# ScalarE step order in a software-pipelined conv plus quantised-FFN kernel: the one-time kernel-scale copies and the per-tile inverse-scale copy

A Trainium2 kernel in raw Bass, reviewed for correctness before it was run.

## The reference

~~~python
import numpy as np
import jax
import jax.numpy as jnp
def _softmax(x, axis=-1):
    return jax.nn.softmax(x, axis=axis)
def _gelu(x):
    return jax.nn.gelu(x, approximate=True)
def _silu(x):
    return jax.nn.silu(x)
def _sigmoid(x):
    return jax.nn.sigmoid(x)
def _layernorm(x, axis=-1, eps=1e-05):
    m = jnp.mean(x, axis=axis, keepdims=True)
    v = jnp.var(x, axis=axis, keepdims=True)
    return (x - m) / jnp.sqrt(v + eps)
def _scatter_add(tgt, idx, src, axis=0):
    return tgt.at[idx].add(src)
def _segment_sum(src, seg, n):
    return jax.ops.segment_sum(src, seg, n)
kernel_name = 'mk_adaln_ffn_d1_seqx_r4_39654d'
def setup_inputs(seed: int=0):
    np.random.seed(seed)
    _w = jnp.asarray
    def _rec_inputs():
        import jax
        import jax.numpy as jnp
        _rk = jax.random.key(seed)
        x = -0.000125 + 0.9999 * jax.random.normal(jax.random.fold_in(_rk, 1), (64, 64, 1024), jnp.float32)
        _lenS = 64 - jax.random.randint(jax.random.fold_in(_rk, 7), (64,), 0, max(1, 64 // 4) + 1, jnp.int32)
        _lenS2 = 64 - jax.random.randint(jax.random.fold_in(_rk, 8), (64,), 0, max(1, 64 // 4) + 1, jnp.int32)
        cond_128 = 0.0061147 + 1.02565 * jax.random.normal(jax.random.fold_in(_rk, 11), (64, 128), jnp.float32)
        fside_S_0 = -0.022604 + 0.987366 * jax.random.normal(jax.random.fold_in(_rk, 12), (64,), jnp.float32)
        return (x, cond_128, fside_S_0)
    x, cond_128, fside_S_0 = _rec_inputs()
    def _L0_cond_setup():
        import jax, jax.numpy as jnp
        import numpy as np
        from jax import lax
        N, C_IN, L = (32, 64, 1024)
        C_OUT, K, GROUPS = (64, 9, 4)
        C_DIM, PAD, STRIDE = (128, 4, 1)
        key = jax.random.key(seed)
        k1, k2, k3, k4, k5 = jax.random.split(key, 5)
        x = jax.random.normal(k1, (N, C_IN, L), dtype=jnp.float32)
        c = jax.random.normal(k2, (N, C_DIM), dtype=jnp.float32)
        weight = jax.random.normal(k3, (C_OUT, C_IN // GROUPS, K), dtype=jnp.float32)
        c_weight = jax.random.normal(k4, (C_OUT, C_DIM), dtype=jnp.float32)
        bias = jax.random.normal(k5, (C_OUT,), dtype=jnp.float32)
        return {'x': x, 'c': c, 'weight': weight, 'c_weight': c_weight, 'bias': bias}
    _L0_cond_all = _L0_cond_setup()
    _L0_cond_in = {k: v for k, v in _L0_cond_all.items() if k in ('weight', 'c_weight')}
    del _L0_cond_all
    def _L0_ffn_setup():
        import jax, jax.numpy as jnp
        import numpy as np
        def _fake_quant(x, bits, axis):
            bound = float(2 ** (bits - 1) - 1)
            absmax = jax.lax.stop_gradient(jnp.max(jnp.abs(x), axis=axis, keepdims=True))
            scale = absmax / bound
            scale = jnp.where(scale == 0.0, jnp.ones_like(scale), scale)
            s = x / scale
            clipped = jnp.clip(s, -bound, bound)
            rounded = clipped + jax.lax.stop_gradient(jnp.round(clipped) - clipped)
            return rounded * scale
        key = jax.random.key(seed)
        k1, k2, k3 = jax.random.split(key, 3)
        B, S, D, F = (4, 512, 1024, 1024)
        x = jax.random.normal(k1, (B, S, D), dtype=jnp.float32)
        kernel = jax.random.normal(k2, (D, F), dtype=jnp.float32) / np.sqrt(D)
        bias = jax.random.normal(k3, (F,), dtype=jnp.float32) * 0.01
        return {'x': x, 'kernel': kernel, 'bias': bias}
    _L0_ffn_all = _L0_ffn_setup()
    _L0_ffn_in = {k: v for k, v in _L0_ffn_all.items() if k in ('kernel', 'bias')}
    del _L0_ffn_all
    return {'x': x, 'cond_128': cond_128, 'fside_S_0': fside_S_0, 'L0_cond_weight': _L0_cond_in['weight'], 'L0_cond_c_weight': _L0_cond_in['c_weight'], 'L0_ffn_kernel': _L0_ffn_in['kernel'], 'L0_ffn_bias': _L0_ffn_in['bias']}
def reference(x, cond_128, fside_S_0, L0_cond_weight, L0_cond_c_weight, L0_ffn_kernel, L0_ffn_bias):
    import jax
    import jax.numpy as jnp
    def _L0_cond_ref(x, c, weight, c_weight, bias):
        import jax, jax.numpy as jnp
        import numpy as np
        from jax import lax
        N, C_IN, L = (32, 64, 1024)
        C_OUT, K, GROUPS = (64, 9, 4)
        C_DIM, PAD, STRIDE = (128, 4, 1)
        out = lax.conv_general_dilated(x, weight, window_strides=(STRIDE,), padding=[(PAD, PAD)], dimension_numbers=('NCH', 'OIH', 'NCH'), feature_group_count=GROUPS)
        ctx = jnp.einsum('nd,od->no', c, c_weight)
        out = out + ctx[:, :, None] + bias[None, :, None]
        return out
    def _L0_ffn_ref(x, kernel, bias):
        import jax, jax.numpy as jnp
        import numpy as np
        def _fake_quant(x, bits, axis):
            bound = float(2 ** (bits - 1) - 1)
            absmax = jax.lax.stop_gradient(jnp.max(jnp.abs(x), axis=axis, keepdims=True))
            scale = absmax / bound
            scale = jnp.where(scale == 0.0, jnp.ones_like(scale), scale)
            s = x / scale
            clipped = jnp.clip(s, -bound, bound)
            rounded = clipped + jax.lax.stop_gradient(jnp.round(clipped) - clipped)
            return rounded * scale
        xq = _fake_quant(x, bits=8, axis=-1)
        kq = _fake_quant(kernel, bits=8, axis=0)
        y = jnp.einsum('bsd,df->bsf', xq, kq)
        bq16 = _fake_quant(bias, bits=16, axis=-1)
        y = y + bq16[None, None, :]
        out = _fake_quant(y, bits=8, axis=-1)
        return out
    x = x + _L0_ffn_ref(_L0_cond_ref(x, cond_128, L0_cond_weight, L0_cond_c_weight, fside_S_0), L0_ffn_kernel, L0_ffn_bias)
    return x
_drawn_inputs = setup_inputs
def setup_inputs(seed=0):
    import zlib
    import numpy as np
    out = dict(_drawn_inputs(seed))
    spreads = {}
    factors = {'L0_ffn_bias': 52.705}
    for name, (base, spread) in spreads.items():
        noise = np.random.default_rng([zlib.crc32(name.encode()), seed]).standard_normal(out[name].shape)
        drawn = base * np.exp(spread * noise) if base else spread * noise
        out[name] = jnp.asarray(drawn.astype(out[name].dtype))
    for name, factor in factors.items():
        out[name] = (out[name] * factor).astype(out[name].dtype)
    return out
~~~

## The kernel before

This version deadlocked:

~~~text
DeadlockException: Deadlock detected!
simulate(): machine quiescent with 46 timeline(s) still parked — deadlock:
  core 0 I-1376: parked on SemWait { wait: SyncWait { sync_type: semaphore, id: 139, ant_name: Some("col_turned"), wait_mode: sem_ge_imm, wait_value: Some(1), wait_reg: None }, receive_overhead_ns: 7 }
  core 0 I-1378: parked on DeviceAcquire { device: Engine { engine: DVE, component: WAIT_STAGE }, role: OTHER, parts: DeviceParts { mask: 65535, mode: 0 } }
  core 0 I-1380: parked on DeviceAcquire { device: Engine { engine: DVE, component: WAIT_STAGE }, role: OTHER, parts: DeviceParts { mask: 65535, mode: 0 } }
  core 0 I-1382: parked on DeviceAcquire { device: Engine { engine: DVE, component: WAIT_STAGE }, role: OTHER, parts: DeviceParts { mask: 65535, mode: 0 } }
  core 0 I-1383: parked on DeviceAcquire { device: Engine { engine: DVE, component: WAIT_STAGE }, role: OTHER, parts: DeviceParts { mask: 65535, mode: 0 } }
  core 0 I-1385: parked on DeviceAcquire { device: Engine { engine: DVE, component: WAIT_STAGE }, role: OTHER, parts: DeviceParts { mask: 65535, mode: 0 } }
  core 0 I-1387: parked on DeviceAcquire { device: Engine { engine: DVE, component: WAIT_STAGE }, role: OTHER, parts: DeviceParts { mask: 65535, mode: 0 } }
  core 0 I-179: parked on SemWait { wait: SyncWait { sync_type: semaphore, id: 135, ant_name: Some("hi_made"), wait_mode: sem_ge_imm, wait_value: Some(4), wait_reg: None }, receive_overhead_ns: 8 }
[cut]
~~~

~~~python
from contextlib import ExitStack
import concourse.bass as bass
from concourse import mybir
ALU = mybir.AluOpType
ACT = mybir.ActivationFunctionType
F32 = mybir.dt.float32
F32R = mybir.dt.float32r
BF16 = mybir.dt.bfloat16
I16 = mybir.dt.int16
AX_X = mybir.AxisListType.X
P = 128
N, C, L = 64, 64, 1024
GROUPS, TAPS, C_DIM = 4, 9, 128
CG = C // GROUPS
Q = P // CG
BLOCKS = L // Q
WIN = BLOCKS + 1
PAD = TAPS // 2
TILES = N * C // P
NG = 2 * GROUPS
F = 1024
HALF = 512
PARTS = 3
CK = PARTS * TILES
TINY = 2.0 ** -126
LAG = 4
UNROLL = 2
def build(nc, xw, xr, wt, cond_t, cw_t, cond_bias, ker, bias, out):
    with ExitStack() as ctx:
        def sb(name, shape, dt):
            return ctx.enter_context(nc.sbuf_tensor(name, shape, dt))
        def ps(name, shape):
            return ctx.enter_context(nc.psum_tensor(name, shape, F32))
        def sem(name):
            return ctx.enter_context(nc.semaphore(name))
        ident = sb("ident", [P, P], F32)
        zeros = sb("zeros", [P, P], F32)
        select = sb("select", [CK, TILES], BF16)
        w_raw = sb("w_raw", [P, 2, Q, GROUPS, CG], F32)
        w_hi = sb("w_hi", [P, 2, GROUPS, Q, CG], F32R)
        w_lo = sb("w_lo", [P, 2, GROUPS, Q, CG], F32R)
        condt = sb("condt", [C_DIM, N], F32)
        cond3 = sb("cond3", [C_DIM, 2, PARTS, TILES], F32)
        cwt = sb("cwt", [C_DIM, C], F32)
        cbias = sb("cbias", [CK, C], F32)
        ctx_f = sb("ctx_f", [CK, 2, C], F32)
        ctx_rest = sb("ctx_rest", [CK, 2, 2, C], F32)
        ctx_part = sb("ctx_part", [CK, PARTS, 2, C], BF16)
        ctx3 = sb("ctx3", [CK, 2, C], BF16)
        k_raw = sb("k_raw", [P, Q, F], F32)
        k_max = sb("k_max", [P, F], F32)
        k_maxt = sb("k_maxt", [P, Q], F32)
        k_scale = sb("k_scale", [P, Q], F32)
        k_inv = sb("k_inv", [P, Q], F32)
        k_scale_b = sb("k_scale_b", [P, F], F32)
        k_inv_b = sb("k_inv_b", [P, F], F32)
        k_int = sb("k_int", [P, 2, F], I16)
        kq = sb("kq", [P, Q, F], BF16)
        b_row = sb("b_row", [P, F], F32)
        b_stat = sb("b_stat", [P, 4], F32)
        b_int = sb("b_int", [P, F], I16)
        bq = sb("bq", [P, F], F32)
        xwin = sb("xwin", [P, 2, NG * WIN], F32)
        x_hi = sb("x_hi", [P, 2, NG * WIN], F32R)
        x_lo = sb("x_lo", [P, 2, NG * WIN], F32R)
        col_max = sb("col_max", [P, P], F32)
        row_max = sb("row_max", [P, 2], F32)
        row_scale = sb("row_scale", [P, 2], F32)
        row_inv = sb("row_inv", [P, 2], F32)
        inv_b = sb("inv_b", [P, P], F32)
        a_int = sb("a_int", [P, Q, P], I16)
        a_t = sb("a_t", [P, 2, Q, P], BF16)
        y = sb("y", [P, 2, F], F32)
        y_max = sb("y_max", [P, 2], F32)
        y_scale = sb("y_scale", [P, 2], F32)
        y_inv = sb("y_inv", [P, 2], F32)
        y_int = sb("y_int", [P, F], I16)
        xrow = sb("xrow", [P, 2, F], F32)
        o_sb = sb("o_sb", [P, 2, F], F32)
        conv_ps = ps("conv_ps", [P, 2, 2, HALF])
        dense_ps = ps("dense_ps", [P, 2, HALF])
        colt_ps = ps("colt_ps", [P, HALF])
        invb_ps = ps("invb_ps", [P, HALF])
        s = {name: sem(name) for name in (
            "w_in", "cond_in", "k_in", "b_in", "w_zero", "ident_zero", "ident_made", "select_made",
            "cond_made", "ctx_mm", "ctx_sum", "ctx_p1", "ctx_r1", "ctx_p2", "ctx_r2", "ctx_p3", "ctx_made",
            "w_hi_made", "w_made", "k_max_made", "k_turned", "k_maxt_made", "k_scale_made",
            "k_inv_made", "k_scale_spread", "k_scale_copied", "k_inv_spread", "k_inv_copied",
            "k_rounded", "k_made", "b_max_made", "b_scale_made", "b_inv_made", "b_rounded", "b_made",
            "hi_made", "lo_made", "conv_made", "col_max_made", "col_turned", "row_max_made",
            "row_scale_made", "row_inv_made", "inv_spread", "inv_copied", "a_rounded", "a_made",
            "dense_made", "scaled", "biased", "y_max_made", "y_scale_made", "y_inv_made",
            "y_rounded", "y_dequantised", "summed")}
        xwin_in = [sem("xwin_in0"), sem("xwin_in1")]
        xrow_in = [sem("xrow_in0"), sem("xrow_in1")]
        stored = [sem("stored0"), sem("stored1")]
        block = ctx.enter_context(nc.Block())
        def wait(eng, name, value):
            if isinstance(value, int) and value <= 0:
                return
            eng.wait_ge(s[name] if isinstance(name, str) else name, value)
        def steps(eng, step, first, last):
            lo = LAG + UNROLL
            hi = TILES - UNROLL
            for k in range(first, lo):
                step(k, k % UNROLL, k // UNROLL)
            with eng.Fori(lo // UNROLL, hi // UNROLL) as pair:
                for par in range(UNROLL):
                    step(pair * UNROLL + par, par, pair)
            for k in range(hi, last):
                step(k, k % UNROLL, k // UNROLL)
        def there(t):
            return not isinstance(t, int) or 0 <= t < TILES
        def transfers(pair, par, ahead):
            return pair + (par + ahead) // UNROLL + 1
        @block.sync
        def _(sp):
            for ns in range(2):
                sp.dma_start(xwin[:, ns, :], xw[ns]).then_inc(xwin_in[ns], 16)
            for part in range(4):
                sp.dma_start(k_raw[:, 2 * part:2 * part + 2, :],
                             ker.rearrange("(b q) f -> b q f", q=Q)[:, 2 * part:2 * part + 2, :]
                             ).then_inc(s["k_in"], 16)
            def step(k, par, pair):
                if there(k + 2):
                    wait(sp, "lo_made", k + 1)
                    sp.dma_start(xwin[:, par, :], xw[k + 2]).then_inc(xwin_in[par], 16)
                if there(k - 2):
                    wait(sp, "summed", k - 3)
                    sp.dma_start(xrow[:, par, :], xr[k - 2]).then_inc(xrow_in[par], 16)
                if there(k - 5):
                    wait(sp, "summed", k - 4)
                    sp.dma_start(out[k - 5], o_sb[:, 1 - par, :]).then_inc(stored[1 - par], 16)
            steps(sp, step, 0, TILES + LAG + 1)
            for par in range(2):
                sp.wait_ge(stored[par], 16 * (TILES // 2))
        @block.gpsimd
        def _(pool):
            pool.memset(w_raw[:], 0.0).then_inc(s["w_zero"], 1)
            pool.memset(zeros[:], 0.0).then_inc(s["ident_zero"], 1)
            pool.wait_ge(s["ident_zero"], 1)
            pool.affine_select(out=ident[:], in_=zeros[:], compare_op=ALU.not_equal, fill=1.0,
                               base=0, pattern=[[-1, P]], channel_multiplier=1
                               ).then_inc(s["ident_made"], 1)
            def step(k, par, pair):
                t = k + 1
                if there(t):
                    wait(pool, "hi_made", t + 1)
                    wait(pool, "conv_made", t - 1)
                    pool.tensor_tensor(x_lo[:, 1 - par, :], xwin[:, 1 - par, :],
                                       x_hi[:, 1 - par, :].bitcast(F32), ALU.subtract
                                       ).then_inc(s["lo_made"], 1)
                for t, h, p in ((k - 3, 1, 1 - par), (k - 2, 0, par)):
                    if h == 0 and there(k - 4):
                        wait(pool, "y_dequantised", k - 3)
                        wait(pool, xrow_in[par], 16 * transfers(pair, par, -4))
                        pool.tensor_tensor(o_sb[:, par, :], o_sb[:, par, :], xrow[:, par, :],
                                           ALU.add).then_inc(s["summed"], 1)
                    if there(t):
                        wait(pool, "b_made", 1)
                        wait(pool, "scaled", 2 * t + h + 1)
                        hs = slice(h * HALF, (h + 1) * HALF)
                        pool.tensor_tensor(y[:, p, hs], y[:, p, hs], bq[:, hs], ALU.add
                                           ).then_inc(s["biased"], 1)
            steps(pool, step, -1, TILES + LAG)
        @block.scalar
        def _(act):
            act.dma_start(condt[:], cond_t).then_inc(s["cond_in"], 16)
            act.dma_start(cwt[:], cw_t).then_inc(s["cond_in"], 16)
            act.dma_start(cbias[:], cond_bias.partition_broadcast(CK)).then_inc(s["cond_in"], 16)
            act.wait_ge(s["w_zero"], 1)
            for w in range(2 * Q):
                q0, q1 = max(0, w - TAPS + 1), min(Q - 1, w)
                k0 = TAPS - 1 - w + q0
                act.dma_start(w_raw[(w % Q) * CG:(w % Q + 1) * CG, w // Q, q0:q1 + 1],
                              wt[:, k0:k0 + q1 - q0 + 1]).then_inc(s["w_in"], 16)
            act.dma_start(b_row[:], bias.partition_broadcast(P)).then_inc(s["b_in"], 16)
            def hi_part(t, p, nth):
                wait(act, xwin_in[p], 16 * nth)
                wait(act, "conv_made", t - 1)
                act.copy(x_hi[:, p, :], xwin[:, p, :]).then_inc(s["hi_made"], 1)
            hi_part(0, 0, 1)
            act.wait_ge(s["w_in"], 16 * 2 * Q)
            for ch in range(2):
                act.copy(w_hi[:, ch], w_raw[:, ch].rearrange("p q g o -> p g q o")
                         ).then_inc(s["w_hi_made"], 1)
            hi_part(1, 1, 1)
            act.wait_ge(s["b_inv_made"], 1)
            act.activation(b_int[:], b_row[:], ACT.Copy, scale=b_stat[:, 2:3]
                           ).then_inc(s["b_rounded"], 1)
            act.wait_ge(s["b_rounded"], 1)
            act.activation(bq[:], b_int[:], ACT.Copy, scale=b_stat[:, 1:2]
                           ).then_inc(s["b_made"], 1)
            def step(k, par, pair):
                t = k + 1
                if there(t) and not (isinstance(t, int) and t < 2):
                    hi_part(t, 1 - par, transfers(pair, par, 1))
                t = k - 4
                if there(t):
                    wait(act, "y_inv_made", t + 1)
                    act.activation(y_int[:], y[:, par, :], ACT.Copy, scale=y_inv[:, par:par + 1]
                                   ).then_inc(s["y_rounded"], 1)
                    wait(act, stored[par], 16 * (transfers(pair, par, -4) - 1))
                    wait(act, "y_rounded", t + 1)
                    act.activation(o_sb[:, par, :], y_int[:], ACT.Copy,
                                   scale=y_scale[:, par:par + 1]).then_inc(s["y_dequantised"], 1)
                t = k - 1
                if there(t):
                    wait(act, "inv_spread", t + 1)
                    wait(act, "a_rounded", t)
                    act.copy(inv_b[:], invb_ps[:, 0:P]).then_inc(s["inv_copied"], 1)
                if isinstance(k, int) and k == 1:
                    act.wait_ge(s["k_scale_spread"], 1)
                    act.copy(k_scale_b[:], dense_ps[:].rearrange("p h f -> p (h f)")
                             ).then_inc(s["k_scale_copied"], 1)
                    act.wait_ge(s["k_inv_spread"], 1)
                    act.copy(k_inv_b[:], dense_ps[:].rearrange("p h f -> p (h f)")
                             ).then_inc(s["k_inv_copied"], 1)
            steps(act, step, 0, TILES + LAG)
        @block.tensor
        def _(pe):
            pe.wait_ge(s["cond_made"], 1)
            for ns in range(2):
                mm = pe.matmul(colt_ps[0:CK, ns * C:(ns + 1) * C],
                               cond3[:, ns].rearrange("d p t -> d (p t)"), cwt[:],
                               start=True, stop=True)
            mm.then_inc(s["ctx_mm"], 1)
            def conv(t, p):
                wait(pe, "lo_made", t + 1)
                wait(pe, "a_rounded", t - 1)
                for ns in range(2):
                    bank = conv_ps[:, p, ns, :]
                    pe.matmul(bank, select[:, bass.ds(t, 1)].to_broadcast([CK, P]),
                              ctx3[:, ns].rearrange("k (g o) -> k g o", g=GROUPS).unsqueeze(2)
                              .to_broadcast([CK, GROUPS, Q, CG]),
                              start=True, stop=False, skip_group_check=True)
                    for g in range(GROUPS):
                        for ch in range(2):
                            at = (ns * GROUPS + g) * WIN + ch
                            hi, lo = x_hi[:, p, at:at + BLOCKS], x_lo[:, p, at:at + BLOCKS]
                            for x, w in ((lo, w_hi), (hi, w_lo), (hi, w_hi)):
                                mm = pe.matmul(bank[:, g * P:(g + 1) * P], x,
                                               w[:, ch, g].rearrange("p q o -> p (q o)"),
                                               start=False, stop=False, skip_group_check=True)
                mm.then_inc(s["conv_made"], 1)
            def turn_max(t):
                wait(pe, "col_max_made", t + 1)
                wait(pe, "row_max_made", t)
                pe.transpose(colt_ps[:, 0:P], col_max[:], ident[:]).then_inc(s["col_turned"], 1)
            def spread_inv(t, p):
                wait(pe, "row_inv_made", t + 1)
                wait(pe, "inv_copied", t)
                pe.matmul(invb_ps[:, 0:P], row_inv[:, p:p + 1].to_broadcast([P, P]), ident[:],
                          start=True, stop=True).then_inc(s["inv_spread"], 1)
            def dense(t, p, h):
                if h == 0:
                    wait(pe, "a_made", t + 1)
                wait(pe, "scaled", 2 * t - 1 + h)
                for q in range(Q):
                    mm = pe.matmul(dense_ps[:, h, :], a_t[:, p, q, :],
                                   kq[:, q, h * HALF:(h + 1) * HALF],
                                   start=(q == 0), stop=(q == Q - 1))
                mm.then_inc(s["dense_made"], 1)
            def kernel_scales():
                pe.wait_ge(s["k_max_made"], 1)
                flat = dense_ps[:].rearrange("p h f -> p (h f)")
                for j in range(F // P):
                    mm = pe.transpose(flat[:, j * P:(j + 1) * P], k_max[:, j * P:(j + 1) * P],
                                      ident[:])
                mm.then_inc(s["k_turned"], 1)
                for src, ready, done in ((k_scale, "k_inv_made", "k_scale_spread"),
                                         (k_inv, "k_scale_copied", "k_inv_spread")):
                    pe.wait_ge(s[ready], 1)
                    for j in range(F // P):
                        mm = pe.matmul(flat[:, j * P:(j + 1) * P],
                                       src[:, j:j + 1].to_broadcast([P, P]), ident[:],
                                       start=True, stop=True)
                    mm.then_inc(s[done], 1)
                pe.wait_ge(s["k_inv_copied"], 1)
            pe.wait_ge(s["ident_made"], 1)
            pe.wait_ge(s["w_made"], 1)
            pe.wait_ge(s["ctx_made"], 1)
            def step(k, par, pair):
                if there(k):
                    conv(k, par)
                if isinstance(k, int) and k == 1:
                    kernel_scales()
                if there(k - 1):
                    turn_max(k - 1)
                    spread_inv(k - 1, 1 - par)
                if isinstance(k, int) and k == 2:
                    pe.wait_ge(s["k_made"], Q)
                if there(k - 2):
                    dense(k - 2, par, 0)
                    dense(k - 2, par, 1)
            steps(pe, step, 0, TILES + LAG)
        @block.vector
        def _(dve):
            dve.wait_ge(s["cond_in"], 48)
            dve.tensor_copy(cond3[:], condt[:].rearrange("d (t n) -> d n t", n=2).unsqueeze(2)
                            .to_broadcast([C_DIM, 2, PARTS, TILES])).then_inc(s["cond_made"], 1)
            dve.wait_ge(s["ident_made"], 1)
            for part in range(PARTS):
                rows = slice(part * TILES, (part + 1) * TILES)
                dve.tensor_copy(select[rows, :], ident[rows, rows]).then_inc(s["select_made"], 1)
            dve.wait_ge(s["ctx_mm"], 1)
            dve.tensor_tensor(ctx_f[:], colt_ps[0:CK, 0:2 * C].rearrange("k (n c) -> k n c", n=2),
                              cbias[:].unsqueeze(1).to_broadcast([CK, 2, C]), ALU.add
                              ).then_inc(s["ctx_sum"], 1)
            dve.wait_ge(s["ctx_sum"], 1)
            dve.tensor_copy(ctx_part[:, 0], ctx_f[:]).then_inc(s["ctx_p1"], 1)
            dve.wait_ge(s["ctx_p1"], 1)
            dve.tensor_tensor(ctx_rest[:, 0], ctx_f[:], ctx_part[:, 0], ALU.subtract
                              ).then_inc(s["ctx_r1"], 1)
            dve.wait_ge(s["ctx_r1"], 1)
            dve.tensor_copy(ctx_part[:, 1], ctx_rest[:, 0]).then_inc(s["ctx_p2"], 1)
            dve.wait_ge(s["ctx_p2"], 1)
            dve.tensor_tensor(ctx_rest[:, 1], ctx_rest[:, 0], ctx_part[:, 1], ALU.subtract
                              ).then_inc(s["ctx_r2"], 1)
            dve.wait_ge(s["ctx_r2"], 1)
            dve.tensor_copy(ctx_part[:, 2], ctx_rest[:, 1]).then_inc(s["ctx_p3"], 1)
            dve.wait_ge(s["ctx_p3"], 1)
            dve.wait_ge(s["select_made"], PARTS)
            for part in range(PARTS):
                rows = slice(part * TILES, (part + 1) * TILES)
                ins = dve.tensor_copy(ctx3[rows], ctx_part[rows, part])
            ins.then_inc(s["ctx_made"], 1)
            dve.wait_ge(s["w_hi_made"], 2)
            for ch in range(2):
                ins = dve.tensor_tensor(w_lo[:, ch], w_raw[:, ch].rearrange("p q g o -> p g q o"),
                                        w_hi[:, ch].bitcast(F32), ALU.subtract)
            ins.then_inc(s["w_made"], 1)
            dve.wait_ge(s["b_in"], 16)
            dve.tensor_reduce(b_stat[:, 0:1], b_row[:], AX_X, ALU.max, apply_absolute_value=True
                              ).then_inc(s["b_max_made"], 1)
            dve.wait_ge(s["b_max_made"], 1)
            dve.tensor_scalar(b_stat[:, 1:2], b_stat[:, 0:1], 1.0 / 32767, TINY, ALU.mult, ALU.max
                              ).then_inc(s["b_scale_made"], 1)
            dve.wait_ge(s["b_scale_made"], 1)
            dve.reciprocal(b_stat[:, 2:3], b_stat[:, 1:2]).then_inc(s["b_inv_made"], 1)
            def kernel_quant():
                dve.wait_ge(s["k_in"], 64)
                dve.tensor_reduce(k_max[:], k_raw[:].rearrange("p q f -> p f q"), AX_X, ALU.max,
                                  apply_absolute_value=True).then_inc(s["k_max_made"], 1)
                dve.wait_ge(s["k_turned"], 1)
                dve.tensor_reduce(k_maxt[:], dense_ps[:].rearrange("p h (j b) -> p (h j) b", b=P),
                                  AX_X, ALU.max).then_inc(s["k_maxt_made"], 1)
                dve.wait_ge(s["k_maxt_made"], 1)
                dve.tensor_scalar(k_scale[:], k_maxt[:], 1.0 / 127, TINY, ALU.mult, ALU.max
                                  ).then_inc(s["k_scale_made"], 1)
                dve.wait_ge(s["k_scale_made"], 1)
                dve.reciprocal(k_inv[:], k_scale[:]).then_inc(s["k_inv_made"], 1)
            def kernel_round():
                dve.wait_ge(s["k_inv_copied"], 1)
                for q in range(Q):
                    dve.tensor_tensor(k_int[:, q % 2], k_raw[:, q], k_inv_b[:], ALU.mult
                                      ).then_inc(s["k_rounded"], 1)
                    dve.wait_ge(s["k_rounded"], q + 1)
                    dve.tensor_copy(kq[:, q], k_int[:, q % 2]).then_inc(s["k_made"], 1)
            def step(k, par, pair):
                t = k - 1
                if there(t):
                    wait(dve, "conv_made", t + 1)
                    wait(dve, "col_turned", t)
                    for ns in range(2):
                        ins = dve.tensor_reduce(
                            col_max[:, ns * C:(ns + 1) * C].rearrange("b (g o) -> b g o", g=GROUPS),
                            conv_ps[:, 1 - par, ns, :].rearrange("b (g q o) -> b g o q", q=Q, o=CG),
                            AX_X, ALU.max, apply_absolute_value=True)
                    ins.then_inc(s["col_max_made"], 1)
                if there(k - 3):
                    scale_half(k - 3, 1 - par, 1)
                if there(t):
                    p = 1 - par
                    wait(dve, "col_turned", t + 1)
                    dve.tensor_reduce(row_max[:, p:p + 1], colt_ps[:, 0:P], AX_X, ALU.max
                                      ).then_inc(s["row_max_made"], 1)
                    wait(dve, "row_max_made", t + 1)
                    dve.tensor_scalar(row_scale[:, p:p + 1], row_max[:, p:p + 1], 1.0 / 127, TINY,
                                      ALU.mult, ALU.max).then_inc(s["row_scale_made"], 1)
                    wait(dve, "row_scale_made", t + 1)
                    wait(dve, "inv_spread", t - 1)
                    dve.reciprocal(row_inv[:, p:p + 1], row_scale[:, p:p + 1]
                                   ).then_inc(s["row_inv_made"], 1)
                if isinstance(k, int) and k == 2:
                    kernel_round()
                if there(t):
                    wait(dve, "inv_copied", t + 1)
                    inv = inv_b[:].rearrange("b (n g o) -> b n g o", n=2, g=GROUPS)
                    for ns in range(2):
                        ins = dve.tensor_tensor(
                            a_int[:].rearrange("b q (n g o) -> b n g q o", n=2, g=GROUPS)[:, ns],
                            conv_ps[:, 1 - par, ns, :].rearrange("b (g q o) -> b g q o", q=Q, o=CG),
                            inv[:, ns].unsqueeze(2).to_broadcast([P, GROUPS, Q, CG]), ALU.mult)
                    ins.then_inc(s["a_rounded"], 1)
                    wait(dve, "a_rounded", t + 1)
                    wait(dve, "dense_made", 2 * t - 2)
                    dve.tensor_copy(a_t[:, 1 - par], a_int[:]).then_inc(s["a_made"], 1)
                if there(k - 2):
                    scale_half(k - 2, par, 0)
                t = k - 3
                if there(t):
                    p = 1 - par
                    wait(dve, "biased", 2 * t + 2)
                    dve.tensor_reduce(y_max[:, p:p + 1], y[:, p, :], AX_X, ALU.max,
                                      apply_absolute_value=True).then_inc(s["y_max_made"], 1)
                    wait(dve, "y_max_made", t + 1)
                    wait(dve, "y_dequantised", t - 1)
                    dve.tensor_scalar(y_scale[:, p:p + 1], y_max[:, p:p + 1], 1.0 / 127, TINY,
                                      ALU.mult, ALU.max).then_inc(s["y_scale_made"], 1)
                    wait(dve, "y_scale_made", t + 1)
                    dve.reciprocal(y_inv[:, p:p + 1], y_scale[:, p:p + 1]
                                   ).then_inc(s["y_inv_made"], 1)
            def scale_half(t, p, h):
                wait(dve, "dense_made", 2 * t + h + 1)
                wait(dve, "y_rounded", t - 1)
                if isinstance(t, int) and t == 0:
                    dve.wait_ge(s["k_scale_copied"], 1)
                hs = slice(h * HALF, (h + 1) * HALF)
                dve.scalar_tensor_tensor(out=y[:, p, hs], in0=dense_ps[:, h, :],
                                         scalar=row_scale[:, p:p + 1], in1=k_scale_b[:, hs],
                                         op0=ALU.mult, op1=ALU.mult).then_inc(s["scaled"], 1)
            kernel_quant()
            steps(dve, step, 0, TILES + LAG)
def kernel(x, cond_128, fside_S_0, L0_cond_weight, L0_cond_c_weight, L0_ffn_kernel, L0_ffn_bias):
    import numpy as np
    import concourse.bacc as bacc
    from concourse.bass_utils import run_bass_kernel_spmd
    x = np.ascontiguousarray(x)
    padded = np.pad(x, ((0, 0), (0, 0), (PAD, PAD)))
    windows = padded.reshape(TILES, 2, GROUPS, CG, WIN, Q).transpose(0, 5, 3, 1, 2, 4)
    taps = np.asarray(L0_cond_weight).reshape(GROUPS, CG, CG, TAPS)[..., ::-1].transpose(2, 3, 0, 1)
    arrays = {
        "x_windows": windows.reshape(TILES, P, NG * WIN),
        "x_rows": x.reshape(TILES, P, L),
        "taps": taps,
        "cond_t": np.asarray(cond_128).T,
        "c_weight_t": np.asarray(L0_cond_c_weight).T,
        "cond_bias": np.asarray(fside_S_0),
        "ffn_kernel": np.asarray(L0_ffn_kernel),
        "ffn_bias": np.asarray(L0_ffn_bias),
    }
    arrays = {k: np.ascontiguousarray(v) for k, v in arrays.items()}
    nc = bacc.Bacc("TRN2", target_bir_lowering=False, num_devices=1)
    args = [nc.dram_tensor(k, v.shape, mybir.dt.from_np(v.dtype), kind="ExternalInput").ap()
            for k, v in arrays.items()]
    out = nc.dram_tensor("out", (TILES, P, F), F32, kind="ExternalOutput").ap()
    build(nc, *args, out)
    got = run_bass_kernel_spmd(nc, [arrays], core_ids=[0])
    return got.results[0]["out"].reshape(N, C, F)
~~~

## The change

The kernel runs a grouped 1-D convolution with conditioning, an 8-bit fake-quantised dense layer, output requantisation and a residual add over 32 tiles, with five engines in a hand-synchronised pipeline. The edit reorders ScalarE's `step`. At `k == 1` the two copies that evacuate the broadcast kernel scales from `dense_ps` now come before the copy of tile 0's inverse row scales. ScalarE thereby consumes TensorE's results in the order TensorE produces them, with `kernel_scales()` ahead of `turn_max` and `spread_inv`.

~~~diff
--- before.py
+++ after.py
@@ -203,20 +203,20 @@
                     wait(act, stored[par], 16 * (transfers(pair, par, -4) - 1))
                     wait(act, "y_rounded", t + 1)
                     act.activation(o_sb[:, par, :], y_int[:], ACT.Copy,
                                    scale=y_scale[:, par:par + 1]).then_inc(s["y_dequantised"], 1)
-                t = k - 1
-                if there(t):
-                    wait(act, "inv_spread", t + 1)
-                    wait(act, "a_rounded", t)
-                    act.copy(inv_b[:], invb_ps[:, 0:P]).then_inc(s["inv_copied"], 1)
                 if isinstance(k, int) and k == 1:
                     act.wait_ge(s["k_scale_spread"], 1)
                     act.copy(k_scale_b[:], dense_ps[:].rearrange("p h f -> p (h f)")
                              ).then_inc(s["k_scale_copied"], 1)
                     act.wait_ge(s["k_inv_spread"], 1)
                     act.copy(k_inv_b[:], dense_ps[:].rearrange("p h f -> p (h f)")
                              ).then_inc(s["k_inv_copied"], 1)
+                t = k - 1
+                if there(t):
+                    wait(act, "inv_spread", t + 1)
+                    wait(act, "a_rounded", t)
+                    act.copy(inv_b[:], invb_ps[:, 0:P]).then_inc(s["inv_copied"], 1)
             steps(act, step, 0, TILES + LAG)
         @block.tensor
         def _(pe):
             pe.wait_ge(s["cond_made"], 1)
~~~

## The check

The check is the build for the chip, then a run in the instruction-level simulator with its race detector on. The run must end, and the outputs must be finite and agree with the reference within bounds. The ways it can end:

A. it passes
B. a data race: two accesses to the same memory (SBUF, PSUM or DRAM) that nothing orders, a PSUM bank conflict among them
C. a semaphore race: a wait that different increments can meet, or an increment or clear that is not ordered with a wait and can change what the wait sees
D. deadlock or hang: instructions wait on each other for ever, whether the build finds the cycle, the simulator stops, or the run times out
E. NaN or inf turns up in an output or on the way
F. wrong values: finite, but they differ from the reference by more than the check allows
G. a read of memory that was never written or still holds another tile's data, or an access out of bounds
H. the build refuses the kernel: no space, an operand or instruction that the hardware rules do not allow, or a check of the builder such as low-precision accumulation
I. the chip stops the program with an error

## The review, before the run

**Ordering at k = 1 (highest risk).** TensorE runs `conv(1)`, `kernel_scales()`, `turn_max(0)`, `spread_inv(0)`. `kernel_scales` blocks on `k_scale_copied` and `k_inv_copied`, both from ScalarE. In the old order ScalarE first waited for `inv_spread` ≥ 1, which TensorE issues only afterwards; that was the cycle.

ScalarE now does `hi_part(2)`, which needs `conv_made` ≥ 1 and `xwin_in[0]` ≥ 32, both reachable. It then does the two scale copies, then the wait on `inv_spread`. VectorE's `kernel_quant()` needs `k_turned`, which needs `conv(0)` and `conv(1)`, hence `lo_made` 2 and `hi_made` 2. ScalarE supplies `hi_made` 2 before its steps, and GpSimd then supplies `lo_made` 2.

**k = 2.** TensorE waits `k_made` ≥ 8 after `spread_inv(1)`. VectorE runs `kernel_round()` after `row_inv` and before waiting `inv_copied` ≥ 2, so neither holds the other. `k_inv_copied` is already up.

**Steady state, step k.**
- TensorE `conv(k)` needs `a_rounded` k-1 (VectorE step k-1) and `lo_made` k+1 (GpSimd step k-1).
- `dense(k-2)` needs `a_made` k-1 and `scaled` 2k-5 and 2k-4. The last comes from `scale_half(k-3, 1-par, 1)`, which VectorE issues before waiting on this step's `col_turned`.
- GpSimd adds the bias of (k-3, 1) before waiting on `y_dequantised` k-3, so VectorE's `biased` 2k-4 is reachable.
- ScalarE's `stored[par]` wait concerns tile k-6. Sync stores it at step k-1, after GpSimd's step k-1 sum.

Each dependency goes to an earlier step or an earlier place in the same step. No cycle remains.

**Counts.** Loop trips cover k = 6..29, where every `there()` is truly in range. `transfers(pair, par, 1)` equals t//2+1. `transfers(pair, par, -4)-1` equals t//2, which is 0 for tiles 0 and 1 and 16/16 from k = 6. The final `stored` wait is 256 = 16 × 16 stores per slot. Successive DMAs on one `xwin_in`, `xrow_in` or `stored` semaphore are separated by `lo_made`, `summed` or the `stored` wait, so no partial increments mix. `k_in`, `cond_in` and `w_in` are waited at their totals.

**Buffer reuse.**
- `x_hi`, `x_lo`: `conv_made` t-1 covers tile t-2. Safe.
- `conv_ps`: `a_rounded` t-1. `colt_ps`: `row_max_made` t. `invb_ps`: `inv_copied` t. `dense_ps` bank h: `scaled`. The tensors use 4+2+1+1 = 8 banks, and every engine handover of a bank is ordered.
- `dense_ps` during setup: `k_inv_made`, `k_scale_copied` and `k_inv_copied` separate each write from the previous reader.
- `inv_b`: `a_rounded` t. `a_t`: `dense_made` 2t-2. `y`: `y_rounded` t-1. `y_scale`, `y_inv`: `y_dequantised` t-1. `row_inv`: `inv_spread` t-1. `o_sb`: `stored`. All correct.
- Same-engine read-after-write, which the Trainium skill's "VectorE: DVE Perf Modes" page says needs a semaphore, is waited (`row_scale_made`, `a_rounded`, `y_rounded`, `k_rounded`).

**Least trusted place.** `y_int` has one buffer. Tile t+1's write follows tile t's read on ScalarE. In steady state `y_inv_made` passes through VectorE's wait on `inv_copied`, which orders them. In the last steps only the engine's in-order execution does. A read followed by a later write on a FIFO engine should be accepted.

**Layouts.** Window w = ch·8+q against tap w-q' matches `k0`. Output column (g q o) matches the reduce and multiply views. l = 8b+q matches the kernel's `(b q)` rows. The three bf16 context parts are summed through `select`. The open group (`stop=False`) starts with a full-bank `start=True`, and the earlier run already read it.

**Numerics.** Quantised integers are exact in bf16, and 1024·127² = 16.5M is below 2^24. The hi/lo split keeps the convolution near fp32. Multiplying by a reciprocal instead of dividing can flip a rare rounding by one step. Rounding relies on the fp32-to-int16 conversion being to nearest.

**Build.** The earlier version built and simulated to k = 1; only existing instructions moved.

Chances: A 0.79, B 0.06, C 0.02, D 0.04, E 0.01, F 0.05, G 0.01, H 0.01, I 0.01.

Forecast: A

## The result

The version failed with a data race.

~~~text
RaceCondition: Single-core race (core 0)
WRITE(y_int) without proper synchronization with prior op READ(y_int) which is Activation instruction #150, but this WRITE is only synchronized with Activation instructions through #149.
Prior Instruction I-485 : ACT Activation wait:S[y_rounded]>=30 out=[dt.float32@o_sb_set+1024:[[2048, 128], [1, 1024]]] in=[dt.int16@y_int_set:[[1024, 128], [1, 1024]], 0, dt.float32@y_scale_set+1:[[2, 128], [1, 1]], 0] func=ActivationFunctionType.Copy  update:S[y_dequantised]++1
Current Instruction I-487 : ACT Activation wait:S[y_inv_made]>=31 out=[dt.int16@y_int_set:[[1024, 128], [1, 1024]]] in=[dt.float32@y_set:[[2048, 128], [1, 1024]], 0, dt.float32@y_inv_set:[[2, 128], [1, 1]], 0] func=ActivationFunctionType.Copy  update:S[y_rounded]++1
~~~

## The repair

A later version passed the same check. Against the failing version:

~~~diff
--- before.py
+++ after.py
@@ -74,7 +74,7 @@
         y_max = sb("y_max", [P, 2], F32)
         y_scale = sb("y_scale", [P, 2], F32)
         y_inv = sb("y_inv", [P, 2], F32)
-        y_int = sb("y_int", [P, F], I16)
+        y_int = sb("y_int", [P, 2, F], I16)
         xrow = sb("xrow", [P, 2, F], F32)
         o_sb = sb("o_sb", [P, 2, F], F32)
         conv_ps = ps("conv_ps", [P, 2, 2, HALF])
@@ -197,12 +197,13 @@
                     hi_part(t, 1 - par, transfers(pair, par, 1))
                 t = k - 4
                 if there(t):
+                    wait(act, "y_dequantised", t - 1)
                     wait(act, "y_inv_made", t + 1)
-                    act.activation(y_int[:], y[:, par, :], ACT.Copy, scale=y_inv[:, par:par + 1]
+                    act.activation(y_int[:, par], y[:, par, :], ACT.Copy, scale=y_inv[:, par:par + 1]
                                    ).then_inc(s["y_rounded"], 1)
                     wait(act, stored[par], 16 * (transfers(pair, par, -4) - 1))
                     wait(act, "y_rounded", t + 1)
-                    act.activation(o_sb[:, par, :], y_int[:], ACT.Copy,
+                    act.activation(o_sb[:, par, :], y_int[:, par], ACT.Copy,
                                    scale=y_scale[:, par:par + 1]).then_inc(s["y_dequantised"], 1)
                 if isinstance(k, int) and k == 1:
                     act.wait_ge(s["k_scale_spread"], 1)
~~~

## Which parts matter

Each of these was run through the same check:

- only the part of the repair at lines 77 to 77 (from `y_int = sb("y_int", [P, F], I16)`) of the failing version: was refused by the build ("AssertionError: activation free size mismatch: AP[0] has 2048 elements per partition, AP[1] has 1024 elements per partition /   line 166, in build: @block.scalar /   line 219, in _: steps(act, step, 0, TILES + LAG)")
- only the part of the repair at lines 200 to 201 (from `wait(act, "y_inv_made", t + 1)`) of the failing version: was refused by the build ("AssertionError: activation free size mismatch: AP[0] has 1 elements per partition, AP[1] has 1024 elements per partition /   line 166, in build: @block.scalar /   line 220, in _: steps(act, step, 0, TILES + LAG)")
- only the part of the repair at lines 205 to 205 (from `act.activation(o_sb[:, par, :], y_int[:], ACT.Copy,`) of the failing version: was refused by the build ("AssertionError: activation free size mismatch: AP[0] has 1024 elements per partition, AP[1] has 1 elements per partition /   line 166, in build: @block.scalar /   line 219, in _: steps(act, step, 0, TILES + LAG)")
- the repair without its part at lines 77 to 77 (from `y_int = sb("y_int", [P, F], I16)`) of the failing version: was refused by the build ("AssertionError: activation free size mismatch: AP[0] has 1 elements per partition, AP[1] has 1024 elements per partition /   line 166, in build: @block.scalar /   line 220, in _: steps(act, step, 0, TILES + LAG)")
- the repair without its part at lines 200 to 201 (from `wait(act, "y_inv_made", t + 1)`) of the failing version: was refused by the build ("AssertionError: activation free size mismatch: AP[0] has 2048 elements per partition, AP[1] has 1024 elements per partition /   line 166, in build: @block.scalar /   line 219, in _: steps(act, step, 0, TILES + LAG)")
- the repair without its part at lines 205 to 205 (from `act.activation(o_sb[:, par, :], y_int[:], ACT.Copy,`) of the failing version: was refused by the build ("AssertionError: activation free size mismatch: AP[0] has 1024 elements per partition, AP[1] has 2048 elements per partition /   line 166, in build: @block.scalar /   line 220, in _: steps(act, step, 0, TILES + LAG)")

## Why

**The fault.** `y_int` has one slot, `y_int = sb("y_int", [P, F], I16)`. For each tile ScalarE writes it in the activation that increments `y_rounded`. ScalarE then reads it in the activation that increments `y_dequantised`. Nothing in ScalarE's code makes the write for tile t wait for the read for tile t-1. The wait directly before the write is `wait(act, "y_inv_made", t + 1)`, with whatever that implies.

**Which tile.** The reported write waits for `y_inv_made` >= 31, so t + 1 = 31 and it belongs to tile 30, at k = 34. The prior read waits for `y_rounded` >= 30, so it is tile 29's, at k = 33.

The instruction number agrees. Up to tile 29's read, ScalarE issues 20 DMA starts, 32 `x_hi` copies, 2 `w_hi` copies, 2 bias activations, 2 kernel-scale copies, 32 `inv_b` copies and 60 `y` activations, which is 150.

**Why earlier tiles are ordered.** ScalarE's step k handles tile k-4. Its `y_inv_made` value comes from VectorE's step k-1, after `wait(dve, "inv_copied", t + 1)` in that step. The awaited copy is the last activation of ScalarE's step k-1, after that step's `y_int` read. The wait on `y_inv_made` therefore covers the read by accident.

The `inv_b` copy exists only while `there(k - 1)` holds, so the last is in step 32. Tile 29's write is still covered, by VectorE's step 32.

For tile 30 VectorE's step 33 has no `inv_copied` wait left. Its `y_dequantised` wait is for 29, which covers tiles 0 to 28. The latest `y_dequantised` wait before GpSimd's 62nd `biased` is also for 29. The best bound is `y_rounded` >= 30, which is tile 29's rounding, instruction #149. That is the message's "only synchronized with Activation instructions through #149", one short of the read. Tile 31 has the same gap, by reading.

**The moved block.** It is not the cause. The `inv_b` copy followed the `y` pair in both versions. The move let the run get past the deadlock to tile 30, where the race was waiting.

**The repair.** `y_int` gets two slots, and both activations index `par`. Tile 30 then overwrites what tile 28's read (#147) used, and the message itself grants order through #149. The reuse distance becomes two tiles, so ScalarE's own `y_rounded` wait covers it on every tile. This is real ordering, not silence.

The added `wait(act, "y_dequantised", t - 1)` states that order outright. By reading it is redundant: VectorE waits for `y_dequantised` t-1 before the scale that leads to `y_inv_made` t+1.

Every partial repair was refused by the build, because the tile's shape and its two uses must change together. Those runs do not separate the wait from the second slot. Two smaller forms were not run: the two slots without the wait, and one slot with `wait(act, "y_dequantised", t)` before the write.

## On a chip

Probably only the checker objects, but no run shown settles it. The Trainium skill's page "ScalarE: Activation LUTs" says back-to-back ACTIVATEs overlap by about 93 ns, and its page "TensorE: Matmul & The Clock Gate" calls ScalarE's queue strict FIFO, so tile 30's writes would be expected to trail tile 29's reads. No page measures a write after a read on ScalarE without a semaphore.

## The review in hindsight

The review found the place and judged it wrongly. It named `y_int` as the least trusted buffer, saw that steady state is ordered through `inv_copied`, and saw that "In the last steps only the engine's in-order execution does."

The step that failed is the next sentence: "A read followed by a later write on a FIFO engine should be accepted." That assumed the race detector takes program order on one engine as ordering. B got 0.06 and the forecast was A.

The same review had listed same-engine waits as needed for read-after-write and exempted write-after-read because the engine is FIFO, without citing a source.

The kernel also held a contrast. `kernel_round` alternates `k_int[:, q % 2]` on VectorE, so its wait on `k_rounded` for the next write already covers the read two writes back. `y_int` is the same round-then-convert pair on ScalarE without the second slot. Counting the last covered ScalarE instruction at k = 34 would have given the rounding of tile 29, one instruction short of its read.

The deadlock analysis was right as far as the runs show: this run reached tile 30, and the repaired version passed.

## What to carry to other kernels

For every single-slot scratch buffer, find the semaphore that orders the next write after the last read, even when one in-order engine does both; this race detector did not accept program order alone. Repeat the search in the drain steps of a software pipeline, where a stage guarded by a range test disappears and takes with it any wait that was covering a reuse by accident. When an edit clears a deadlock, review the later trips as code that has not yet run.
